# A change to a kernel

A Trainium2 kernel in raw Bass. Each change is traced through the code before it is run; then its result is given, and at the end why.

## The inputs

The reference program's inputs, by name, type and shape:

~~~text
x: float32 [4, 256, 256]
ctx_2048: float32 [4, 256, 256]
itok_BxS_0_1023: int32 [4, 256]
g_xattn: float32 [1]
g_ffn: float32 [1]
L0_xattn_W_kvc: float32 [256, 64]
L0_xattn_W_dq: float32 [256, 96]
L0_xattn_W_uq: float32 [96, 2048]
L0_xattn_W_qr: float32 [96, 1024]
L0_xattn_W_uk: float32 [64, 2048]
L0_xattn_W_kr: float32 [64, 64]
L0_xattn_W_uv: float32 [64, 2048]
L0_xattn_W_o: float32 [2048, 256]
L0_ffn_w1: float32 [1024, 256]
L0_ffn_b1: float32 [1024]
L0_ffn_ln_g: float32 [1024]
L0_ffn_ln_b: float32 [1024]
L0_ffn_w2: float32 [256, 1024]
L0_ffn_b2: float32 [256]
~~~

## The kernel

This version passes the check below. Parts that the changes do not touch are left out, as marked.

~~~python
from contextlib import ExitStack
import numpy as np
import concourse.bass as bass
from concourse import mybir
B, S, D = 4, 256, 256
H, HD, R = 16, 128, 64
KVC, QC = 64, 96
INNER = 1024
LOOKBACK = 8
P = 128
TILES = S // P
DC = D // P
IC = INNER // P
PAIRS = H // 2
GROUP = 4
STEPS = H // GROUP
F = B * TILES
N = F * STEPS
AHEAD = 2
SCALE = float(1.0 / np.sqrt(np.float32(HD + R)))
NEG = -1e30
# ... lines 22 to 24 left out
EYE, IOTA, COS, SIN, CONSTS = 0, P, P + S, P + 3 * S, P + 4 * S
def shape_constants():
    half = R // 2
    freq = (np.float32(1.0) / np.float32(10000.0) ** (np.arange(half, dtype=np.float32) / np.float32(half)))
    ang = np.arange(S, dtype=np.float32)[None, :] * freq.astype(np.float32)[:, None]
    cos, sin = np.cos(ang).astype(np.float32), np.sin(ang).astype(np.float32)
    one = np.ones((KVC, S), np.float32)
    c = np.zeros((P, CONSTS), np.float32)
    c[:, EYE:EYE + P] = np.eye(P, dtype=np.float32)
    c[:, IOTA:IOTA + S] = np.arange(S, dtype=np.float32)[None, :] + LOOKBACK / 2
    c[:, COS:COS + S] = np.concatenate([one, cos, cos])
    c[:, COS + S:COS + 2 * S] = np.concatenate([cos, cos, one])
    c[:, SIN:SIN + S] = np.concatenate([-sin, sin, -sin, sin])
    return c
def build(nc, x, ctx_kv, itok, g_xattn, g_ffn, W_kvc, W_dq, W_uq, W_qr, W_uk, W_kr, W_uv, W_o,
          w1, b1, ln_g, ln_b, w2, b2, consts, out):
    fp32, bf16, i32 = mybir.dt.float32, mybir.dt.bfloat16, mybir.dt.int32
    ALU, ACT, AX = mybir.AluOpType, mybir.ActivationFunctionType, mybir.AxisListType
    KT = S // P
    with ExitStack() as stack:
        def sb(name, shape, dt=fp32):
            return stack.enter_context(nc.sbuf_tensor(name, shape, dt))
        def ps(name, shape, dt=fp32):
            return stack.enter_context(nc.psum_tensor(name, shape, dt))
        def sem(name):
            return stack.enter_context(nc.semaphore(name))
        x_all = sb("x_all", [P, F, D])
        ctx_all = sb("ctx_all", [P, F, D])
# ... lines 53 to 62 stand in the diff
        w2_sb = sb("w2_sb", [P, DC, INNER])
        b1_bc = sb("b1_bc", [P, INNER])
        g_bc = sb("g_bc", [P, INNER])
        lb_bc = sb("lb_bc", [P, INNER])
        b2_bc = sb("b2_bc", [P, D])
        gates = sb("gates", [P, 2])
        wuk = wuk_wuv[0:KVC, :, :]
        wuqT = sb("wuqT", [HD, 2, 4, QC])
        wukT = sb("wukT", [HD, 2, 4, KVC])
# ... lines 72 to 79 stand in the diff
        w1q = sb("w1q", [P, IC * D], bf16)
        w2q = sb("w2q", [P, DC * INNER], bf16)
        eye_b = sb("eye_b", [P, P], bf16)
        ones = sb("ones", [P, P])
        half_neg = sb("half_neg", [P, F])
        eps = sb("eps", [P, F])
        inv_inner = sb("inv_inner", [P, 1])
# ... lines 87 to 103 stand in the diff
        a_mv = sb("a_mv", [P, F, 2])
# ... lines 105 to 111 stand in the diff
        turned = sb("turned", [P, 2, S])
        prob = prob_room[:, :].rearrange("p (n h s) -> p n h s", n=2, h=GROUP)
        probT = probT_room[:, :].rearrange("p (n t h s) -> p n t h s", n=2, t=KT, h=GROUP)
        neg_max = sb("neg_max", [P, 2, GROUP])
        rsum = sb("rsum", [P, 2, GROUP])
        lat = sb("lat", [P, 2, GROUP, KVC])
        latT = sb("latT", [P, PAIRS, P])
# ... lines 119 to 122 left out
        xqT = sb("xqT", [P, DC, P], bf16)
# ... lines 124 to 136 left out
            return x_small[:, i:i + 1]
        def hs(i):
            return h_small[:, i:i + 1]
        bank_pair = ps("bank_pair", [P, 512])
        bank_swap = ps("bank_swap", [P, 512])
        bank_score = ps("bank_score", [P, 2, 512])
        bank_prob = ps("bank_prob", [P, 512])
# ... lines 144 to 150 stand in the diff
        mask_made = sem("mask_made")
        far_ready = sem("far_ready")
        far_turned = sem("far_turned")
# ... lines 154 to 159 stand in the diff
        xn_ready = sem("xn_ready")
        xT_ready = sem("xT_ready")
        xT_copied = sem("xT_copied")
        cT_ready = sem("cT_ready")
        cT_copied = sem("cT_copied")
        qc_ready = sem("qc_ready")
        qc_copied = sem("qc_copied")
        kvc_ready = sem("kvc_ready")
        kvc_copied = sem("kvc_copied")
        kvk_ready = sem("kvk_ready")
        kvk_copied = sem("kvk_copied")
# ... lines 171 to 183 left out
        pair_ready = sem("pair_ready")
        pair_turned = sem("pair_turned")
        pair_half = sem("pair_half")
        pair_done = sem("pair_done")
# ... lines 188 to 221 left out
        eye = cst[:, EYE:EYE + P]
        iota = cst[:, IOTA:IOTA + S]
        cos_tab = cst[:, COS:COS + 2 * S].rearrange("p (e s) -> p e s", e=2)
        sin_tab = cst[:, SIN:SIN + S]
# ... lines 226 to 233 left out
        def choose(eng, main):
# ... lines 235 to 238 left out
            with eng.Else():
                main(KT)
        LEAD = 3
        def run_tiles(eng, body, before=lambda f: None):
# ... lines 243 to 246 left out
            with eng.Fori(LEAD, F - 1) as f:
                before(f)
                body(f)
            for f in range(F - 1, F + LEAD):
                before(f)
                body(f)
        def there(f, lag):
            return not known(f) or 0 <= f - lag < F
# ... lines 255 to 260 stand in the diff
            def load(dst, src, name):
                sp.dma_start(dst, src).then_inc(in_sems[name], 16)
            x_v = x.rearrange("b (t p) d -> p (b t) d", p=P)
# ... lines 264 to 274 stand in the diff
            out_v = out.rearrange("b (t p) d -> (b t) p d", p=P)
            with sp.Fori(0, F) as f:
                sp.wait_ge(y_done, f + 1)
                sp.dma_start(out_v[bass.ds(f, 1), :, :].rearrange("o p d -> p (o d)"), y[:, :]).then_inc(out_stored, 16)
            sp.wait_ge(out_stored, 16 * F)
# ... lines 280 to 315 stand in the diff
            for k in range(AHEAD):
                add_rope_step(0, k)
            links = {"base": 0, "n": 0}
            def link(ins):
                links["n"] += 1
                ins.then_inc(pool_link, 1)
                pool.wait_ge(pool_link, links["base"] + links["n"])
            def small(dst, a, b, op):
                return nc.gpsimd.tensor_tensor(dst, a, b, op)
            pow_half, eps1 = half_neg[:, 0:1], eps[:, 0:1]
            def feed_forward(f, k):
                if k == 1 and there(f, 3):
                    pool.wait_ge(h_sumsq, f - 2)
                    link(small(hs(MS), hs(SQ), inv_inner[:, :], ALU.mult))
                    link(small(hs(MS), hs(MS), eps1, ALU.add))
                    small(hs(RRMS), hs(MS), pow_half, ALU.pow).then_inc(h_rrms, 1)
                if k == 2 and there(f, 1):
                    pool.wait_ge(x_moments, f)
                    link(small(xs(VAR), x_mv[:, 1:2], eps1, ALU.add))
                    small(xs(RSTD), xs(VAR), pow_half, ALU.pow).then_inc(x_rstd, 1)
                    pool.wait_ge(x_rstd, f)
                    link(small(xs(SQ), xs(RSTD), xs(RSTD), ALU.mult))
                    link(small(xs(MS), xs(SQ), x_mv[:, 1:2], ALU.mult))
                    link(small(xs(MS), xs(MS), eps1, ALU.add))
                    small(xs(RRMS), xs(MS), pow_half, ALU.pow).then_inc(x_rrms, 1)
                if k == 3 and there(f, 2):
                    pool.wait_ge(h_moments, f - 1)
                    link(small(hs(VAR), h_mv[:, 1:2], eps1, ALU.add))
                    small(hs(RSTD), hs(VAR), pow_half, ALU.pow).then_inc(h_rstd, 1)
            LINKS = 7
            def before(f):
# ... lines 347 to 349 left out
                if known(f):
                    if f == F - 1:
                        links["base"], links["n"] = links["start"] + (F - 1 - LEAD) * LINKS, 0
# ... lines 353 to 357 left out
                        add_rope_step(*ahead(f, k))
                    feed_forward(f, k)
                assert known(f) or links["n"] == LINKS, links["n"]
            run_tiles(pool, body, before)
        @block.scalar
        def _(act):
            def load(dst, src, name):
# ... lines 365 to 397 stand in the diff
                    act.wait_ge(fold_ready, i - 1)
# ... lines 399 to 404 stand in the diff
                    nc.scalar.copy(wuvT[:, 8 * k:8 * k + 8, :],
                                   bank_ff[:, k, :].rearrange("p (h c) -> p h c", h=8)).then_inc(wuvT_copied, 1)
                if known(f) and f == 1:
                    act.wait_ge(wqT_ready, k + 1)
                    src = bank_ff[:, 1, :].bitcast(bf16)
                    dst = w1T[:, k, :] if k < 2 else w2T[:, 4 * (k - 2):4 * (k - 1), :]
                    if k >= 2:
                        src = src.rearrange("p (c n) -> p c n", c=4)
                    nc.scalar.copy(dst, src).then_inc(wqT_copied, 1)
            def feed_forward_start(f, k):
                if k == 0 and there(f, 2):
                    act.wait_ge(xqT_ready, f - 1)
                    nc.scalar.activation(xqT[:, :, :], bank_ff[:, 1, 0:D].rearrange("p (c s) -> p c s", c=DC),
                                         ACT.Copy, bias=-MAGIC).then_inc(xqT_copied, 1)
                if k == 3 and there(f, 3):
                    copy_h(f, 1)
            def copy_h(f, r):
                act.wait_ge(hqT_ready, 2 * (f - 3) + r + 1)
                nc.scalar.activation(hqT[:, 4 * r:4 * r + 4, :], bank_ff[:, 1 - r, :].rearrange("p (c s) -> p c s", c=4),
                                     ACT.Copy, bias=-MAGIC).then_inc(hqT_copied, 1)
# ... lines 425 to 432 left out
            def sum_squares(f):
                act.wait_ge(h_ready, f - 2)
                nc.scalar.activation(junk[:, :], h[:, :], ACT.Square, accum_out=hs(SQ)).then_inc(h_sumsq, 1)
            def copy_latT(f, k):
# ... lines 437 to 440 left out
                nc.scalar.copy(latT[:, 2 * k:2 * k + 2, :],
                               bank_lat[:, 0:2 * P].rearrange("p (j s) -> p j s", j=2)).then_inc(latT_copied, 1)
            def copy_probT(f, k, kts):
# ... lines 444 to 446 left out
                for kt in range(kts):
                    act.wait_ge(probT_ready, n * kts + kt + 1)
                    nc.scalar.copy(probT[:, k % 2, kt, :, :],
                                   bank_prob[:, :].rearrange("p (h s) -> p h s", h=GROUP)).then_inc(probT_copied, 1)
            def exponentials(f, k, kts):
# ... lines 452 to 456 left out
                for j in range(GROUP):
                    last = nc.scalar.activation(prob[:, k % 2, j, 0:kts * P], src[:, j, :], ACT.Exp,
                                                bias=neg_max[:, k % 2, j:j + 1])
                last.then_inc(exp_done, 1)
            def main(kts):
                def body(f):
                    for k in range(STEPS):
# ... lines 464 to 470 left out
                        if not known(f) or f < F:
                            exponentials(f, k, kts)
                        prepare(f, k)
                        feed_forward_end(f, k)
                run_tiles(act, body)
            choose(act, main)
# ... lines 477 to 532 stand in the diff
                    pe.wait_ge(wt_copied, i)
                for j in range(4):
                    nc.tensor.transpose(bank_score[:, 0, j * QC:(j + 1) * QC], wuq[:, 4 * i + j, :], eye[0:QC, 0:QC])
                    last = nc.tensor.transpose(bank_score[:, 1, j * KVC:(j + 1) * KVC], wuk[:, 4 * i + j, :], eye[0:KVC, 0:KVC])
                last.then_inc(wt_ready, 1)
            transpose_weights(0)
            for i in range(H // 4):
                if i + 1 < H // 4:
                    transpose_weights(i + 1)
                pe.wait_ge(wt_copied, i + 1)
                if i:
                    pe.wait_ge(fold_copied, i)
                for j in range(4):
                    last = nc.tensor.matmul(bank_prob[0:QC, j * KVC:(j + 1) * KVC], wuqT[:, i % 2, j, :], wukT[:, i % 2, j, :],
                                            start=True, stop=True)
                last.then_inc(fold_ready, 1)
            pe.wait_ge(far_ready, 1)
            pe.wait_ge(kvk_copied, B)
            nc.tensor.matmul(bank_ff[0:1, 0, 0:P], farthest[:, 0:1], eye, start=True, stop=True).then_inc(far_turned, 1)
            def project(f, k):
                s = B + step_no(f, k)
                pe.wait_ge(pair_turned, s)
                src = qcT[:, bass.ds(f * P, P)]
                for j in range(2):
                    for e in range(2):
                        nc.tensor.matmul(bank_pair[:, (2 * j + e) * P:(2 * j + e + 1) * P], wcat[:, 2 * k + j, e, :], src,
                                         start=True, stop=True)
                for j in range(2):
                    last = nc.tensor.matmul(bank_swap[:, j * P:(j + 1) * P], wswap[:, 2 * k + j, :], src, start=True, stop=True)
                last.then_inc(pair_ready, 1)
            pe.wait_ge(wcopies, 1)
            pe.wait_ge(fold_copied, H // 4)
            for k in range(AHEAD):
                project(0, k)
            def prepare_mid(f, k):
                if known(f) and f == 0 and k == 0:
                    pe.wait_ge(in_sems["wuv"], 16)
                    pe.wait_ge(wide_ready, 1)
                    for i in range(H // 8):
                        for j in range(8):
                            last = nc.tensor.transpose(bank_ff[:, i, j * KVC:(j + 1) * KVC], wuk_wuv[KVC:P, 8 * i + j, :],
                                                       eye[KVC:P, KVC:P])
                        last.then_inc(wuvT_ready, 1)
            def prepare_end(f, k):
                if known(f) and f == 0:
                    if k == 1:
                        pe.wait_ge(in_sems["wo"], 16)
                        pe.wait_ge(wuvT_copied, 2)
                    if k in (1, 2):
                        for i in (2 * k - 2, 2 * k - 1):
                            if i >= 2:
                                pe.wait_ge(m_copied, i - 1)
                            for j in range(4):
                                hh = 4 * i + j
                                last = nc.tensor.matmul(bank_ff[(j % 2) * KVC:(j % 2 + 1) * KVC, i % 2, (j // 2) * D:(j // 2 + 1) * D],
                                                        wuvT[:, hh, :], wo[:, hh, :], start=True, stop=True)
                            last.then_inc(m_ready, 1)
                    if k == 3:
                        pe.wait_ge(wabs_ready, 1)
                        pe.wait_ge(m_copied, H // 4)
                        nc.tensor.matmul(bank_ff[:, 1, 0:2], ones[:, :], wabs[:, :], start=True, stop=True).then_inc(wtot_ready, 1)
            def transpose_ternary(f, k):
                if known(f) and f == 1:
# ... lines 596 to 598 left out
                    dst = bank_ff[:, 1, :].bitcast(bf16)
                    for j in range(8):
# ... lines 601 to 605 left out
                        last = nc.tensor.transpose(dst[:, j * P:(j + 1) * P], src, eye_b[:, :])
                    last.then_inc(wqT_ready, 1)
            def scores(f, k, kts):
# ... lines 609 to 612 left out
                pe.wait_ge(pair_done, B + n + 1)
                per = GROUP // kts
                b = f // TILES
                for i in range(kts):
                    bank = bank_score[:, k % 2 if kts == 1 else i, :]
                    nc.tensor.matmul(bank.rearrange("p (h s) -> p h s", h=per), eye_b[:, :],
                                     mask[:, bass.ds(f, 1), 0:kts * P].broadcast_to([P, per, kts * P]),
                                     start=True, stop=False, skip_group_check=True)
                    for j in range(per):
                        hh = per * i + j
                        last = nc.tensor.matmul(bank[:, j * kts * P:(j + 1) * kts * P],
                                                qcat[:, k, hh // 2, hh % 2, :], kcat[:, b, hh % 2, 0:kts * P],
                                                start=False, stop=(j == per - 1), skip_group_check=True)
                last.then_inc(score_ready, 1)
            def transpose_probs(f, k, kts):
                n = step_no(f, k)
                pe.wait_ge(exp_done, n + 1)
                for kt in range(kts):
                    if not (known(n) and n * kts + kt == 0):
                        pe.wait_ge(probT_copied, n * kts + kt)
                    for j in range(GROUP):
                        last = nc.tensor.transpose(bank_prob[:, j * P:(j + 1) * P], prob[:, k % 2, j, kt * P:(kt + 1) * P], eye)
                    last.then_inc(probT_ready, 1)
            def values(f, k, kts):
                n = step_no(f, k)
                b = f // TILES
# ... lines 639 to 641 left out
                for j in range(GROUP):
                    for kt in range(kts):
                        last = nc.tensor.matmul(bank_lat[:, j * (KVC + 1):(j + 1) * (KVC + 1)], probT[:, k % 2, kt, j, :],
                                                kvc1[:, b * KT + kt, :], start=(kt == 0), stop=(kt == kts - 1))
                last.then_inc(lat_ready, 1)
            def transpose_lat(f, k):
                pe.wait_ge(lat_done, step_no(f, k) + 1)
                for j in range(2):
                    last = nc.tensor.transpose(bank_lat[:, j * P:(j + 1) * P],
                                               lat[:, k % 2, 2 * j:2 * j + 2, :].rearrange("p h c -> p (h c)"), eye)
                last.then_inc(latT_ready, 1)
            def attn_out(c):
                pe.wait_ge(latT_copied, (c + 1) * STEPS)
                if known(c) and c == 0:
                    pe.wait_ge(m_copied, H // 4)
                else:
                    pe.wait_ge(z_done, c)
                for j in range(PAIRS):
                    last = nc.tensor.matmul(bank_ff[:, 0, 0:D], latT[:, j, :], m_sb[:, j, :],
                                            start=(j == 0), stop=(j == PAIRS - 1))
                last.then_inc(attn_ready, 1)
            def transpose_x(c):
# ... lines 664 to 666 left out
                for j in range(DC):
                    last = nc.tensor.transpose(bank_ff[:, 1, j * P:(j + 1) * P], xl[:, j * P:(j + 1) * P], eye)
                last.then_inc(xqT_ready, 1)
            def up(c):
# ... lines 671 to 673 left out
                for half in range(2):
                    for j in range(DC):
                        last = nc.tensor.matmul(bank_ff[:, half, :], xqT[:, j, :], w1T[:, j, half * 512:(half + 1) * 512],
                                                start=(j == 0), stop=(j == DC - 1))
                last.then_inc(up_ready, 1)
            def transpose_h(c, r, f):
                if r:
                    if there(f, 1):
                        pe.wait_ge(x1_done, f)
                    else:
                        pe.wait_ge(z_done, c + 1 if c + 1 == F else c + 2)
                else:
                    pe.wait_ge(hq_ready, c + 1)
                    pe.wait_ge(z_done, F if known(c) and c + 2 > F else c + 2)
                for j in range(4):
                    last = nc.tensor.transpose(bank_ff[:, 1 - r, j * P:(j + 1) * P], h[:, (4 * r + j) * P:(4 * r + j + 1) * P], eye)
                last.then_inc(hqT_ready, 1)
            def down(c):
                pe.wait_ge(hqT_copied, 2 * c + 2)
                for j in range(IC):
                    last = nc.tensor.matmul(bank_ff[:, 0, 0:D], hqT[:, j, :], w2T[:, j, :], start=(j == 0), stop=(j == IC - 1))
# ... lines 695 to 709 left out
            def main(kts):
                def body(f):
                    for k in range(STEPS):
# ... lines 713 to 715 left out
                        if not known(f) or f < F:
# ... lines 717 to 736 left out
        def _(dve):
            links = {"base": 0, "n": 0}
            def link(ins):
                links["n"] += 1
                ins.then_inc(dve_link, 1)
                dve.wait_ge(dve_link, links["base"] + links["n"])
# ... lines 743 to 746 left out
            nc.vector.memset(kvc1[:, :, KVC:KVC + 1], 1.0)
            dve.wait_ge(in_sems["eye"], 16)
            nc.vector.tensor_copy(eye_b[:, :], eye).then_inc(consts_made, 1)
            def input_moments(i, lo, hi):
                dve.wait_ge(in_sems["x0" if lo == 0 else "x1"], 16)
                for f in range(lo, hi):
                    last = nc.vector.bn_stats(a_stats[:, f, :], x_all[:, f, :])
                link(last)
                for f in range(lo, hi):
                    last = nc.vector.bn_aggr(a_mv[:, f, :], a_stats[:, f, :])
                link(last)
                nc.vector.tensor_scalar(a_var[:, lo:hi], a_mv[:, lo:hi, 1], EPS, None, ALU.add).then_inc(a_var_ready, 1)
            def input_norm(i, lo, hi):
                dve.wait_ge(a_root_ready, i + 1)
                for f in range(lo, hi):
# ... lines 762 to 805 stand in the diff
                nc.vector.tensor_copy(wcat[:, 2 * i:2 * i + 2, 0, 0:KVC], src[:, :, 0, :])
                nc.vector.tensor_copy(wcat[:, 2 * i:2 * i + 2, 1, R:P], src[:, :, 1, :]).then_inc(fold_copied, 1)
            dve.wait_ge(far_turned, 1)
            link(nc.vector.tensor_reduce(farthest[0:1, 1:2], bank_ff[0:1, 0, 0:P], AX.X, ALU.max))
            nc.vector.tensor_scalar(wide[:, :], farthest[0:1, 1:2], mid * mid, None, ALU.is_gt).then_inc(wide_ready, 1)
            def turn_step(f, k):
                s = B + step_no(f, k)
                at = (f % TILES) * P
                cos = cos_tab[:, :, bass.ds(at, P)].unsqueeze(1).broadcast_to([P, 2, 2, P])
                sin = sin_tab[:, bass.ds(at, P)].unsqueeze(1).broadcast_to([P, 2, P])
                dve.wait_ge(pair_ready, s + 1)
                if not (known(f) and f == 0):
                    dve.wait_ge(score_ready, step_no(f, k) - STEPS + 1)
                nc.vector.tensor_tensor(qcat[:, k, :, :, :], bank_pair[:, :].rearrange("p (j e s) -> p j e s", j=2, e=2),
                                        cos, ALU.mult)
                dve.wait_ge(pair_done, B if known(f) and step_no(f, k) < 2 else s - 1)
                nc.vector.tensor_tensor(turned[:, k % 2, :].rearrange("p (j s) -> p j s", j=2),
                                        bank_swap[:, 0:S].rearrange("p (j s) -> p j s", j=2), sin, ALU.mult).then_inc(pair_turned, 1)
            for k in range(AHEAD):
                turn_step(0, k)
            def prepare(f, k):
                if not known(f):
                    return
                if f == 0 and k == 0:
                    dve.wait_ge(in_sems["w1"], 16)
                    nc.vector.tensor_reduce(wabs[:, 0:1], w1_sb[:, :, :], AX.XY, ALU.add, apply_absolute_value=True)
                if f == 0 and k in (1, 2):
                    for i in (2 * k - 2, 2 * k - 1):
                        dve.wait_ge(m_ready, i + 1)
                        nc.vector.tensor_copy(m_sb[:, 2 * i:2 * i + 2, :],
                                              bank_ff[:, i % 2, :].rearrange("p (j n) -> p j n", j=2)).then_inc(m_copied, 1)
                if f == 0 and k == 2:
                    dve.wait_ge(in_sems["w2"], 16)
                    nc.vector.tensor_reduce(wabs[:, 1:2], w2_sb[:, :, :], AX.XY, ALU.add,
                                            apply_absolute_value=True).then_inc(wabs_ready, 1)
                if f == 0 and k == 3:
                    dve.wait_ge(wtot_ready, 1)
                    link(nc.vector.tensor_scalar(wmean[:, :], bank_ff[:, 1, 0:2], 1.0 / (INNER * D), 1e-5, ALU.mult, ALU.max))
                    link(nc.vector.reciprocal(winv[:, :], wmean[:, :]))
                    ternary(0, w1_sb[:, :, :].rearrange("p c n -> p (c n)"), w1q)
                if f == 1 and k == 0:
                    ternary(1, w2_sb[:, :, :].rearrange("p c n -> p (c n)"), w2q)
            def ternary(i, src, dst):
                link(nc.vector.tensor_scalar(src, src, winv[:, i:i + 1], 1.0, ALU.mult, ALU.min))
                link(nc.vector.tensor_scalar(src, src, -1.0, MAGIC, ALU.max, ALU.add))
                nc.vector.tensor_scalar(dst[:, :], src, MAGIC, None, ALU.subtract).then_inc(wq_ready, 1)
            def quantise(src, small, layer, root, count, deq, ready):
# ... lines 853 to 856 left out
                link(nc.vector.tensor_scalar(small(YMAX), small(AMAX), small(RRMS), 1e-5, ALU.mult, ALU.max))
                nc.vector.tensor_scalar(deq, small(YMAX), 1.0 / QMAX, wmean[:, layer:layer + 1], ALU.mult, ALU.mult)
                link(nc.vector.reciprocal(small(YINV), small(YMAX)))
                link(nc.vector.tensor_scalar(small(QMUL), small(YINV), QMAX, small(RRMS), ALU.mult, ALU.mult))
                nc.vector.tensor_scalar(src, src, small(QMUL), MAGIC, ALU.mult, ALU.add).then_inc(ready, 1)
            def take_wait():
                nc.vector.memset(pad[:, :], 0.0)
            def layer_norm_h(f):
                if True:
                    dve.wait_ge(h_rstd, f - 2)
                    link(nc.vector.scalar_tensor_tensor(h[:, :], z[:, :], h_mv[:, 0:1], g_bc[:, :], ALU.subtract, ALU.mult))
                    nc.vector.scalar_tensor_tensor(h[:, :], h[:, :], hs(RSTD), lb_bc[:, :], ALU.mult, ALU.add).then_inc(h_ready, 1)
                pass
            def feed_forward_first(f, k):
                if k == 1 and there(f, 2):
                    dve.wait_ge(up_ready, f - 1)
                    for half in range(2):
                        last = nc.vector.scalar_tensor_tensor(z[:, half * 512:(half + 1) * 512], bank_ff[:, half, :],
                                                              x_deq[:, 0:1], b1_bc[:, half * 512:(half + 1) * 512],
                                                              ALU.mult, ALU.add)
                    last.then_inc(z_done, 1)
            def feed_forward(f, k):
# ... lines 879 to 883 left out
                if k == 2 and there(f, 1):
                    x1 = x_all[:, f - 1, :]
                    dve.wait_ge(attn_ready, f)
                    nc.vector.scalar_tensor_tensor(x1, bank_ff[:, 0, 0:D], tgate[:, 0:1], x1, ALU.mult, ALU.add).then_inc(x1_done, 1)
                    dve.wait_ge(x1_done, f)
                    take_wait()
                    link(nc.vector.bn_stats(x_stats[:, :], x1))
# ... lines 891 to 893 left out
                    link(nc.vector.tensor_scalar(xl[:, :], x1, x_mv[:, 0:1], xs(RSTD), ALU.subtract, ALU.mult))
                    quantise(xl[:, :], xs, 0, x_rrms, f, x_deq[:, 0:1], xq_ready)
                if k == 3 and there(f, 2):
# ... lines 897 to 899 left out
                    link(last)
                    take_wait()
                    nc.vector.bn_aggr(h_mv[:, :], h_stats[:, :]).then_inc(h_moments, 1)
                if k == 3 and there(f, 3):
                    dve.wait_ge(down_ready, f - 2)
                    link(nc.vector.scalar_tensor_tensor(ytmp[:, :], bank_ff[:, 0, 0:D], h_deq[:, 0:1], b2_bc[:, :],
                                                        ALU.mult, ALU.add))
                    if not (known(f) and f == 3):
                        dve.wait_ge(out_stored, 16 * (f - 3))
                    nc.vector.scalar_tensor_tensor(y[:, :], ytmp[:, :], tgate[:, 1:2], x_all[:, f - 3, :],
                                                   ALU.mult, ALU.add).then_inc(y_done, 1)
# ... lines 911 to 917 left out
            def normalise(f, k):
                n = step_no(f, k)
                dve.wait_ge(lat_ready, n + 1)
                src = bank_lat[:, 0:GROUP * (KVC + 1)].rearrange("p (h c) -> p h c", h=GROUP)
                nc.vector.reciprocal(rsum[:, k % 2, :], src[:, :, KVC]).then_inc(rsum_done, 1)
# ... lines 923 to 925 left out
                nc.vector.tensor_tensor(lat[:, k % 2, :, :], src[:, :, 0:KVC],
                                        rsum[:, k % 2, :].unsqueeze(2).broadcast_to([P, GROUP, KVC]),
                                        ALU.mult).then_inc(lat_done, 1)
            dve.wait_ge(gates_done, 1)
            for name in ("b1", "b2", "g", "lb"):
                dve.wait_ge(in_sems[name], 16)
            LINKS = 13
            so_far = links["n"]
            def main(kts):
                links["base"], links["n"] = so_far, 0
                def before(f):
# ... lines 937 to 940 left out
                    elif f == F - 1:
                        links["base"], links["n"] = links["start"] + (F - 1 - LEAD) * LINKS, 0
                def body(f):
                    for k in range(STEPS):
                        n = step_no(f, k)
                        feed_forward_first(f, k)
                        if not known(f) or f < F:
# ... lines 948 to 957 left out
_INS = ['x', 'ctx_2048', 'itok_BxS_0_1023', 'g_xattn', 'g_ffn', 'L0_xattn_W_kvc', 'L0_xattn_W_dq',
# ... lines 959 to 978 left out
~~~

## The check

Each version is built for the chip and then run in the instruction-level simulator with its race detector on. The run must end, and the outputs must be finite and agree with the reference within bounds. A version can fail by a data race, a semaphore race, a deadlock, NaN or inf, wrong values, a read of memory that it has not written, or a refusal by the build. The simulator fills memory that was never written with NaN and refuses most reads of bytes that still belong to an earlier tile.

## Change 1, to the kernel above

~~~diff
--- before.py
+++ after.py
@@ -53,10 +53,9 @@
         seg_i = sb("seg_i", [P, F], i32)
         cst = sb("cst", [P, CONSTS])
         wdq = sb("wdq", [P, DC, QC])
-        wkvc = sb("wkvc", [P, DC, KVC])
-        wkr = sb("wkr", [KVC, R])
+        wkvc = sb("wkvc", [P, DC, 2, KVC])
+        wkr = sb("wkr", [KVC, 2, R])
         wuq = sb("wuq", [QC, H, HD])
-        wqr = sb("wqr", [QC, H, R])
         wuk_wuv = sb("wuk_wuv", [P, H, HD])
         wo = sb("wo", [HD, H, D])
         w1_sb = sb("w1_sb", [P, IC, D])
@@ -72,8 +71,7 @@
         wuvT = sb("wuvT", [HD, H, KVC])
         wcat = sb("wcat", [QC, PAIRS, 2, P])
         wswap = sb("wswap", [QC, PAIRS, P])
-        kcat_w = sb("kcat_w", [KVC, 2, P])
-        kswap_w = sb("kswap_w", [KVC, P])
+        wkr_swap = sb("wkr_swap", [KVC, 2, R])
         m_sb = sb("m_sb", [P, PAIRS, D])
         w1T = sb("w1T", [P, DC, INNER], bf16)
         w2T = sb("w2T", [P, IC, D], bf16)
@@ -87,17 +85,16 @@
         pad = sb("pad", [P, 1])
         mask = sb("mask", [P, F, S], bf16)
         seg_f = sb("seg_f", [P, F])
+        neg_seg = sb("neg_seg", [P, F])
         far = sb("far", [P, F])
         farthest = sb("farthest", [P, 2])
         wide = sb("wide", [1, 1], i32)
-        dist = sb("dist", [P, 2, S])
         tgate = sb("tgate", [P, 2])
         wabs = sb("wabs", [P, 2])
         wmean = sb("wmean", [P, 2])
         winv = sb("winv", [P, 2])
         prob_room = sb("prob_room", [P, 2 * GROUP * KT * P])
-        xnT = prob_room[:, 0:DC * S].rearrange("p (c s) -> p c s", c=DC)
-        ctxT = prob_room[:, DC * S:2 * DC * S].rearrange("p (c s) -> p c s", c=DC)
+        xnT, ctxT = (prob_room[:, o:o + 2 * DC * S].rearrange("p (n c s) -> p n c s", n=2, c=DC) for o in (0, 2 * DC * S))
         probT_room = sb("probT_room", [P, 2 * KT * GROUP * P])
         xn = probT_room[:, :].rearrange("p (f n) -> p f n", f=F)
         a_stats = sb("a_stats", [P, F, 6])
@@ -105,7 +102,6 @@
         a_var = sb("a_var", [P, F])
         a_root = sb("a_root", [P, F])
         qcT = sb("qcT", [QC, B * S])
-        kvcT = sb("kvcT", [KVC, S])
         kcat = sb("kcat", [P, B, 2, S])
         kvc1 = sb("kvc1", [P, B * KT, KVC + 1])
         qcat = sb("qcat", [P, STEPS, 2, 2, P])
@@ -144,7 +140,7 @@
         bank_lat = ps("bank_lat", [P, 512])
         bank_ff = ps("bank_ff", [P, 2, 512])
         in_sems = {n: sem("in_" + n) for n in (
-            "x0", "x1", "ctx0", "ctx1", "seg", "eye", "rope", "wdq", "wkvc", "wkr", "wuq", "wqr", "wuk", "wuv",
+            "x0", "x1", "ctx0", "ctx1", "seg", "eye", "rope", "wdq", "wkvc", "wkr", "wuq", "wqr0", "wqr1", "wuk", "wuv",
             "wo", "w1", "w2", "b1", "g", "lb", "b2", "gate0", "gate1")}
         out_stored = sem("out_stored")
         consts_made = sem("consts_made")
@@ -154,6 +150,8 @@
         wide_ready = sem("wide_ready")
         kweights = sem("kweights")
         wcopies = sem("wcopies")
+        seg_ready = sem("seg_ready")
+        dist_ready = sem("dist_ready")
         gates_done = sem("gates_done")
         a_var_ready = sem("a_var_ready")
         a_root_ready = sem("a_root_ready")
@@ -255,6 +253,10 @@
         def score_banks(k, kts):
             banks = bank_score[:, k % 2, :] if kts == 1 else bank_score[:, :, :].rearrange("p i s -> p (i s)")
             return banks.rearrange("p (h s) -> p h s", h=GROUP)
+        def input_banks(b):
+            return bank_score if b % 2 == 0 else bank_ff
+        def square_dist(i):
+            return (z if i < F // 2 else h)[:, i % (F // 2) * S:(i % (F // 2) + 1) * S]
         block = stack.enter_context(nc.Block())
         @block.sync
         def _(sp):
@@ -264,11 +266,20 @@
             load(cst[:, 0:COS], consts[:, 0:COS], "eye")
             load(x_all[:, 0:TILES, :], x_v[:, 0:TILES, :], "x0")
             load(wdq[:, :, :], W_dq.rearrange("(c p) n -> p c n", p=P), "wdq")
+            load(cst[:, COS:CONSTS], consts[:, COS:CONSTS], "rope")
             load(x_all[:, TILES:F, :], x_v[:, TILES:F, :], "x1")
+            wqr_pair = W_qr.rearrange("k (j e n) -> k j e n", e=2, n=R)
+            load(wcat[:, :, 0, KVC:P], wqr_pair[:, :, 0, :], "wqr0")
+            load(wcat[:, :, 1, 0:R], wqr_pair[:, :, 1, :], "wqr1")
             load(wuq[:, :, :], W_uq.rearrange("k (h n) -> k h n", h=H), "wuq")
             load(wuk, W_uk.rearrange("k (h n) -> k h n", h=H), "wuk")
+            load(wuk_wuv[KVC:P, :, :], W_uv.rearrange("k (h n) -> k h n", h=H), "wuv")
             load(wo[:, :, :], W_o.rearrange("(h p) n -> p h n", p=P), "wo")
+            load(gates[:, 0:1], g_xattn.partition_broadcast(P), "gate0")
+            load(gates[:, 1:2], g_ffn.partition_broadcast(P), "gate1")
+            load(w1_sb[:, :, :], w1.rearrange("(c p) n -> p c n", p=P), "w1")
             load(w2_sb[:, :, :], w2.rearrange("(c p) n -> p c n", p=P), "w2")
+            load(b1_bc[:, :], b1.partition_broadcast(P), "b1")
             load(g_bc[:, :], ln_g.partition_broadcast(P), "g")
             load(lb_bc[:, :], ln_b.partition_broadcast(P), "lb")
             load(b2_bc[:, :], b2.partition_broadcast(P), "b2")
@@ -280,36 +291,29 @@
         @block.gpsimd
         def _(pool):
             half = R // 2
-            pool.wait_ge(in_sems["eye"], 16)
-            pool.wait_ge(in_sems["wkr"], 16)
-            nc.gpsimd.tensor_copy(kcat_w[:, 0, 0:KVC], eye[0:KVC, 0:KVC])
-            nc.gpsimd.tensor_copy(kcat_w[:, 0, KVC:P], wkr[:, :])
-            nc.gpsimd.tensor_copy(kcat_w[:, 1, 0:R], wkr[:, :])
-            nc.gpsimd.tensor_copy(kcat_w[:, 1, R:P], eye[0:KVC, 0:KVC])
-            for o in (0, R):
-                nc.gpsimd.tensor_copy(kswap_w[:, o:o + half], wkr[:, half:R])
-                last = nc.gpsimd.tensor_copy(kswap_w[:, o + half:o + R], wkr[:, 0:half])
-            last.then_inc(kweights, 1)
             pool.wait_ge(consts_made, 1)
-            for i, (lo, hi) in enumerate(((0, TILES), (TILES, F))):
+            def input_root(i, lo, hi):
                 pool.wait_ge(a_var_ready, i + 1)
                 nc.gpsimd.tensor_tensor(a_root[:, lo:hi], a_var[:, lo:hi], half_neg[:, lo:hi], ALU.pow).then_inc(a_root_ready, 1)
-            pool.wait_ge(in_sems["wqr"], 16)
-            wqr_pair = wqr[:, :, :].rearrange("k (j e) n -> k j e n", e=2)
-            nc.gpsimd.tensor_copy(wcat[:, :, 0, KVC:P], wqr_pair[:, :, 0, :])
-            nc.gpsimd.tensor_copy(wcat[:, :, 1, 0:R], wqr_pair[:, :, 1, :])
-            for o, e in ((0, 1), (R, 0)):
-                nc.gpsimd.tensor_copy(wswap[:, :, o:o + half], wqr_pair[:, :, e, half:R])
-                last = nc.gpsimd.tensor_copy(wswap[:, :, o + half:o + R], wqr_pair[:, :, e, 0:half])
-            last.then_inc(wcopies, 1)
+            input_root(0, 0, TILES)
+            pool.wait_ge(in_sems["wkvc"], 16)
+            nc.gpsimd.tensor_copy(wkvc[:, :, 1, :], wkvc[:, :, 0, :]).then_inc(kweights, 1)
+            pool.wait_ge(in_sems["wkr"], 16)
+            for e in range(2):
+                nc.gpsimd.tensor_copy(wkr_swap[:, e, 0:half], wkr[:, 0, half:R])
+                nc.gpsimd.tensor_copy(wkr_swap[:, e, half:R], wkr[:, 0, 0:half])
+            nc.gpsimd.tensor_copy(wkr[:, 1, :], wkr[:, 0, :]).then_inc(kweights, 1)
+            input_root(1, TILES, F)
             def add_rope(even, odd, add_even, add_odd, s):
                 pool.wait_ge(pair_turned, s + 1)
                 nc.gpsimd.tensor_tensor(odd, odd, add_odd, ALU.add).then_inc(pair_half, 1)
                 pool.wait_ge(pair_half, s + 1)
                 nc.gpsimd.tensor_tensor(even, even, add_even, ALU.add).then_inc(pair_done, 1)
                 pool.wait_ge(pair_done, s + 1)
-            with pool.Fori(0, B) as b:
-                add_rope(kcat[KVC:P, b, 0, :], kcat[0:R, b, 1, :], turned[KVC:P, 0, :], turned[0:R, 0, :], b)
+            with pool.Fori(0, B // 2) as i:
+                for e in range(2):
+                    b = 2 * i + e
+                    add_rope(kcat[KVC:P, b, 0, :], kcat[0:R, b, 1, :], turned[KVC:P, e, :], turned[0:R, e, :], b)
             def add_rope_step(f, k):
                 t = turned[:, k % 2, :].rearrange("p (j s) -> p j s", j=2)
                 add_rope(qcat[KVC:P, k, :, 0, :], qcat[0:R, k, :, 1, :], t[KVC:P, :, :], t[0:R, :, :], B + step_no(f, k))
@@ -365,33 +369,46 @@
                 act.dma_start(dst, src).then_inc(in_sems[name], 16)
             ctx_v = ctx_kv.rearrange("b (t p) d -> p (b t) d", p=P)
             load(ctx_all[:, 0:TILES, :], ctx_v[:, 0:TILES, :], "ctx0")
-            load(wkvc[:, :, :], W_kvc.rearrange("(c p) n -> p c n", p=P), "wkvc")
-            load(wkr[:, :], W_kr, "wkr")
+            load(wkvc[:, :, 0, :], W_kvc.rearrange("(c p) n -> p c n", p=P), "wkvc")
+            load(wkr[:, 0, :], W_kr, "wkr")
             load(ctx_all[:, TILES:F, :], ctx_v[:, TILES:F, :], "ctx1")
-            load(cst[:, COS:CONSTS], consts[:, COS:CONSTS], "rope")
             with nc.allow_non_contiguous_dma(reason="1024 token numbers"):
                 load(seg_i[:, :], itok.rearrange("b (t p) -> p (b t)", p=P), "seg")
-            load(wqr[:, :, :], W_qr.rearrange("k (h n) -> k h n", h=H), "wqr")
-            load(gates[:, 0:1], g_xattn.partition_broadcast(P), "gate0")
-            load(gates[:, 1:2], g_ffn.partition_broadcast(P), "gate1")
-            load(wuk_wuv[KVC:P, :, :], W_uv.rearrange("k (h n) -> k h n", h=H), "wuv")
-            load(w1_sb[:, :, :], w1.rearrange("(c p) n -> p c n", p=P), "w1")
-            load(b1_bc[:, :], b1.partition_broadcast(P), "b1")
-            act.wait_ge(consts_made, 1)
-            for b in range(B):
+            def copy_x(b):
                 act.wait_ge(xT_ready, b + 1)
-                nc.scalar.copy(xnT, bank_score[:, 0, :].rearrange("p (c s) -> p c s", c=DC)).then_inc(xT_copied, 1)
+                if b >= 2:
+                    act.wait_ge(qc_ready, b - 1)
+                nc.scalar.copy(xnT[:, b % 2, :, :], input_banks(b)[:, 0, :].rearrange("p (c s) -> p c s", c=DC)).then_inc(xT_copied, 1)
+            def copy_latents(b):
                 act.wait_ge(kvc_ready, b + 1)
-                nc.scalar.copy(kvcT[:, :], bank_lat[0:KVC, 0:S]).then_inc(kvc_copied, 1)
+                nc.scalar.copy(kcat[0:KVC, b, 0, :], bank_lat[0:KVC, 0:S])
+                nc.scalar.copy(kcat[KVC:P, b, 1, :], bank_lat[KVC:P, 0:S]).then_inc(kvc_copied, 1)
                 act.wait_ge(qc_ready, b + 1)
                 nc.scalar.activation(qcT[:, b * S:(b + 1) * S], bank_prob[0:QC, 0:S], ACT.Copy,
                                      scale=SCALE).then_inc(qc_copied, 1)
+            def copy_keys(b):
                 act.wait_ge(kvk_ready, b + 1)
                 nc.scalar.copy(kvc1[:, b * KT:(b + 1) * KT, 0:KVC],
-                               bank_ff[:, 0, 0:KT * KVC].rearrange("p (t c) -> p t c", t=KT)).then_inc(kvk_copied, 1)
-            act.wait_ge(in_sems["gate0"], 16)
-            act.wait_ge(in_sems["gate1"], 16)
-            nc.scalar.activation(tgate[:, :], gates[:, :], ACT.Tanh).then_inc(gates_done, 1)
+                               bank_lat[:, S:S + KT * KVC].rearrange("p (t c) -> p t c", t=KT)).then_inc(kvk_copied, 1)
+            act.wait_ge(consts_made, 1)
+            copy_x(0)
+            copy_latents(0)
+            for b in range(1, B):
+                copy_x(b)
+                copy_keys(b - 1)
+                if b == 1:
+                    act.wait_ge(seg_ready, 1)
+                    for i in range(F):
+                        last = nc.scalar.activation(square_dist(i), iota, ACT.Square, bias=neg_seg[:, i:i + 1])
+                    last.then_inc(dist_ready, 1)
+                copy_latents(b)
+            copy_keys(B - 1)
+            half = R // 2
+            for e, o in ((1, 0), (0, KVC)):
+                act.wait_ge(in_sems[f"wqr{e}"], 16)
+                nc.scalar.copy(wswap[:, :, o:o + half], wcat[:, :, e, o + half:o + R])
+                last = nc.scalar.copy(wswap[:, :, o + half:o + R], wcat[:, :, e, o:o + half])
+            last.then_inc(wcopies, 1)
             for i in range(H // 4):
                 act.wait_ge(wt_ready, i + 1)
                 if i >= 2:
@@ -399,6 +416,9 @@
                 nc.scalar.copy(wuqT[:, i % 2, :, :], bank_score[:, 0, 0:4 * QC].rearrange("p (h c) -> p h c", h=4))
                 nc.scalar.copy(wukT[:, i % 2, :, :],
                                bank_score[:, 1, 0:4 * KVC].rearrange("p (h c) -> p h c", h=4)).then_inc(wt_copied, 1)
+            act.wait_ge(in_sems["gate0"], 16)
+            act.wait_ge(in_sems["gate1"], 16)
+            nc.scalar.activation(tgate[:, :], gates[:, :], ACT.Tanh).then_inc(gates_done, 1)
             def prepare(f, k):
                 if known(f) and f == 0 and k < 2:
                     act.wait_ge(wuvT_ready, k + 1)
@@ -477,56 +497,66 @@
         @block.tensor
         def _(pe):
             pe.wait_ge(in_sems["eye"], 16)
-            for b in range(B):
+            def transpose_inputs(b):
+                banks = input_banks(b)
                 pe.wait_ge(in_sems["ctx0" if b == 0 else "ctx1"], 16)
-                if b:
-                    pe.wait_ge(cT_copied, b)
+                if b >= 2:
+                    pe.wait_ge(cT_copied, b - 1)
                 for t in range(TILES):
                     for c in range(DC):
-                        last = nc.tensor.transpose(bank_score[:, 1, c * S + t * P:c * S + (t + 1) * P],
+                        last = nc.tensor.transpose(banks[:, 1, c * S + t * P:c * S + (t + 1) * P],
                                                    ctx_all[:, b * TILES + t, c * P:(c + 1) * P], eye)
                 last.then_inc(cT_ready, 1)
                 pe.wait_ge(xn_ready, 1 if b == 0 else 2)
-                if b:
-                    pe.wait_ge(xT_copied, b)
+                if b >= 2:
+                    pe.wait_ge(xT_copied, b - 1)
                 for t in range(TILES):
                     for c in range(DC):
-                        last = nc.tensor.transpose(bank_score[:, 0, c * S + t * P:c * S + (t + 1) * P],
+                        last = nc.tensor.transpose(banks[:, 0, c * S + t * P:c * S + (t + 1) * P],
                                                    xn[:, b * TILES + t, c * P:(c + 1) * P], eye)
                 last.then_inc(xT_ready, 1)
-                if b == 0:
-                    pe.wait_ge(in_sems["wkvc"], 16)
-                    pe.wait_ge(in_sems["wdq"], 16)
+            def latents(b):
                 pe.wait_ge(cT_copied, b + 1)
                 if b:
                     pe.wait_ge(kvc_copied, b)
+                else:
+                    pe.wait_ge(kweights, 1)
+                    pe.wait_ge(in_sems["wdq"], 16)
                 for c in range(DC):
-                    last = nc.tensor.matmul(bank_lat[0:KVC, 0:S], wkvc[:, c, :], ctxT[:, c, :], start=(c == 0), stop=(c == DC - 1))
+                    last = nc.tensor.matmul(bank_lat[:, 0:S], wkvc[:, c, :, :].rearrange("p e n -> p (e n)"), ctxT[:, b % 2, c, :],
+                                            start=(c == 0), stop=(c == DC - 1))
                 last.then_inc(kvc_ready, 1)
                 pe.wait_ge(xT_copied, b + 1)
                 if b:
                     pe.wait_ge(qc_copied, b)
                 for c in range(DC):
-                    last = nc.tensor.matmul(bank_prob[0:QC, 0:S], wdq[:, c, :], xnT[:, c, :], start=(c == 0), stop=(c == DC - 1))
+                    last = nc.tensor.matmul(bank_prob[0:QC, 0:S], wdq[:, c, :], xnT[:, b % 2, c, :], start=(c == 0), stop=(c == DC - 1))
                 last.then_inc(qc_ready, 1)
+            def keys(b):
                 pe.wait_ge(kvc_copied, b + 1)
                 if b:
                     pe.wait_ge(pair_turned, b)
                 else:
-                    pe.wait_ge(kweights, 1)
-                for e in range(2):
-                    nc.tensor.matmul(bank_pair[:, e * S:(e + 1) * S], kcat_w[:, e, :], kvcT[:, :], start=True, stop=True)
-                nc.tensor.matmul(bank_swap[:, 0:S], kswap_w[:, :], kvcT[:, :], start=True, stop=True).then_inc(pair_ready, 1)
+                    pe.wait_ge(kweights, 2)
+                kvcT = kcat[0:KVC, b, 0, :]
+                nc.tensor.matmul(bank_pair[:, 0:S], wkr[:, :, :].rearrange("k e n -> k (e n)"), kvcT, start=True, stop=True)
+                nc.tensor.matmul(bank_swap[:, 0:S], wkr_swap[:, :, :].rearrange("k e n -> k (e n)"), kvcT,
+                                 start=True, stop=True).then_inc(pair_ready, 1)
                 if b:
                     pe.wait_ge(kvk_copied, b)
                 for kt in range(KT):
-                    last = nc.tensor.transpose(bank_ff[:, 0, kt * KVC:(kt + 1) * KVC], kvcT[:, kt * P:(kt + 1) * P],
+                    last = nc.tensor.transpose(bank_lat[:, S + kt * KVC:S + (kt + 1) * KVC], kcat[0:KVC, b, 0, kt * P:(kt + 1) * P],
                                                eye[0:KVC, 0:KVC])
                 last.then_inc(kvk_ready, 1)
+            transpose_inputs(0)
+            latents(0)
+            for b in range(1, B):
+                transpose_inputs(b)
+                keys(b - 1)
+                latents(b)
+            keys(B - 1)
             pe.wait_ge(in_sems["wuq"], 16)
             pe.wait_ge(in_sems["wuk"], 16)
-            pe.wait_ge(xT_copied, B)
-            pe.wait_ge(cT_copied, B)
             pe.wait_ge(qc_copied, B)
             def transpose_weights(i):
                 if i:
@@ -762,44 +792,42 @@
                     last = nc.vector.tensor_scalar(xn[:, f, :], x_all[:, f, :], a_mv[:, f, 0:1], a_root[:, f:f + 1],
                                                    ALU.subtract, ALU.mult)
                 last.then_inc(xn_ready, 1)
-            def turn(dst, cos, swapped, sin, slot, s):
-                dve.wait_ge(pair_ready, s + 1)
-                nc.vector.tensor_tensor(dst, bank_pair[:, :], cos, ALU.mult)
-                nc.vector.tensor_tensor(turned[:, slot, :].rearrange("p (j s) -> p j s", j=2) if len(sin.shape) == 3 else turned[:, slot, :],
-                                        swapped, sin, ALU.mult).then_inc(pair_turned, 1)
-            def input_keys(b):
+            def copy_ctx(b):
                 dve.wait_ge(cT_ready, b + 1)
-                if b:
-                    dve.wait_ge(kvc_ready, b)
-                nc.vector.tensor_copy(ctxT, bank_score[:, 1, :].rearrange("p (c s) -> p c s", c=DC)).then_inc(cT_copied, 1)
+                if b >= 2:
+                    dve.wait_ge(kvc_ready, b - 1)
+                nc.vector.tensor_copy(ctxT[:, b % 2, :, :],
+                                      input_banks(b)[:, 1, :].rearrange("p (c s) -> p c s", c=DC)).then_inc(cT_copied, 1)
             def turn_keys(b):
                 dve.wait_ge(pair_ready, b + 1)
-                nc.vector.tensor_tensor(kcat[:, b, :, :], bank_pair[:, :].rearrange("p (e s) -> p e s", e=2), cos_tab, ALU.mult)
-                if b:
-                    dve.wait_ge(pair_done, b)
-                nc.vector.tensor_tensor(turned[:, 0, :], bank_swap[:, 0:S], sin_tab, ALU.mult).then_inc(pair_turned, 1)
+                nc.vector.tensor_tensor(kcat[KVC:P, b, 0, :], bank_pair[KVC:P, 0:S], cos_tab[KVC:P, 0, :], ALU.mult)
+                nc.vector.tensor_tensor(kcat[0:R, b, 1, :], bank_pair[0:R, 0:S], cos_tab[0:R, 1, :], ALU.mult)
+                if b >= 2:
+                    dve.wait_ge(pair_done, b - 1)
+                nc.vector.tensor_tensor(turned[:, b % 2, :], bank_swap[:, 0:S], sin_tab, ALU.mult).then_inc(pair_turned, 1)
             input_moments(0, 0, TILES)
             input_norm(0, 0, TILES)
-            input_keys(0)
+            copy_ctx(0)
             input_moments(1, TILES, F)
-            dve.wait_ge(in_sems["rope"], 16)
-            turn_keys(0)
-            input_norm(1, TILES, F)
-            for b in range(1, B):
-                input_keys(b)
-                turn_keys(b)
             mid = (P - 1) / 2
             dve.wait_ge(in_sems["seg"], 16)
             link(nc.vector.tensor_copy(seg_f[:, :], seg_i[:, :]))
+            nc.vector.tensor_scalar(neg_seg[:, :], seg_f[:, :], -1.0, None, ALU.mult).then_inc(seg_ready, 1)
             link(nc.vector.tensor_scalar(far[:, :], seg_f[:, :], mid, None, ALU.subtract))
             link(nc.vector.tensor_tensor(far[:, :], far[:, :], far[:, :], ALU.mult))
             nc.vector.tensor_reduce(farthest[:, 0:1], far[:, :], AX.X, ALU.max).then_inc(far_ready, 1)
-            for i in range(F):
-                d = dist[:, i % 2, :]
-                link(nc.vector.tensor_scalar(d, iota, seg_f[:, i:i + 1], None, ALU.subtract))
-                link(nc.vector.tensor_tensor(d, d, d, ALU.mult))
-                last = nc.vector.tensor_scalar(mask[:, i, :], d, (LOOKBACK / 2) ** 2, NEG, ALU.is_gt, ALU.mult)
+            input_norm(1, TILES, F)
+            dve.wait_ge(in_sems["rope"], 16)
+            for b in range(1, B):
+                copy_ctx(b)
+                turn_keys(b - 1)
+            dve.wait_ge(dist_ready, 1)
+            for i, room in enumerate((z, h)):
+                last = nc.vector.tensor_scalar(mask[:, i * F // 2:(i + 1) * F // 2, :],
+                                               room[:, :].rearrange("p (f s) -> p f s", s=S),
+                                               (LOOKBACK / 2) ** 2, NEG, ALU.is_gt, ALU.mult)
             last.then_inc(mask_made, 1)
+            turn_keys(B - 1)
             for i in range(H // 4):
                 dve.wait_ge(fold_ready, i + 1)
                 src = bank_prob[0:QC, 0:4 * KVC].rearrange("k (j e c) -> k j e c", e=2, c=KVC)
~~~

### Trace

**Step 1. The hunks, in order.**
- Buffers: `wkvc` [P,2,2,64], `wkr` [64,2,64], new `wkr_swap` and `neg_seg`. `wqr`, `kcat_w`, `kswap_w`, `dist` and `kvcT` go. `xnT` and `ctxT` get two slots in `prob_room`.
- Semaphores: `wqr` splits into `wqr0`/`wqr1`; `seg_ready` and `dist_ready` are new.
- Helpers: `input_banks(b)` alternates `bank_score` and `bank_ff`; `square_dist(i)` uses `z` and `h`.
- Sync queue: takes rope, the `wcat` halves, wuv, gates, w1 and b1.
- Pool: doubles `wkvc` and `wkr`, fills `wkr_swap`, runs two roots, walks the key loop in pairs.
- Scalar: writes latents straight into `kcat`, copies keys from `bank_lat[:, S:]`, squares the distances, fills `wswap`.
- Tensor: split into `transpose_inputs`, `latents`, `keys`; key transposes move from `bank_ff` to `bank_lat`.
- Vector: `copy_ctx`, reordered mask work, half-width `turn_keys`.

**Step 2. Room and shapes.** `prob_room` has 2*4*2*128 = 2048 columns. The views take 0..1024 and 1024..2048, each 2*2*256. SBUF shrinks per partition: removals are 4096+1024+512+2048+1024 bytes, additions 512+256+512+32. `z` is sliced to 1024 columns by its halves and `h` by `(4 * r + j)`, so four 256-column squares fit in each. No PSUM tensor is added.

**Step 3. Is the new key algebra the same?** The stationary `wkr` flattened is [64,128], two copies, so `bank_pair[:, 0:S]` carries raw rope keys on partitions 0..63 and 64..127. `kcat[KVC:P, b, 0]` takes the upper half times `cos_tab[KVC:P, 0]` and `kcat[0:R, b, 1]` the lower half times `cos_tab[0:R, 1]`. The old identity columns multiplied by `one` are replaced by Scalar copies from the doubled `wkvc`, lower half to e=0 and upper half to e=1. `wkr_swap` repeats the old half-swap. Values agree.

**Step 4. `wcat` and `wswap`.** For (e=1, o=0), `wswap[0:32]` receives `wcat[..,1,32:64]`, which is odd-head columns 32..63; for (e=0, o=64), `wswap[64:96]` receives even-head columns 32..63. Both match the old code. `wcopies` follows both `wqr0` and `wqr1` waits, so PE's `pe.wait_ge(wcopies, 1)` also covers the DMA'd parts of `wcat`. The fold writes other columns. Closed.

**Step 5. Weights on Pool.** `kweights` reaches 1 after the `wkvc` copy and 2 after the `wkr` copies. `latents(0)` waits for 1 and `keys(0)` for 2. All the copies stay on partitions of one core each, and each Q7 is FIFO, so the last increment covers the earlier copies.

**Step 6. Double-slot reuse.**
- At b=2, `copy_ctx` waits `kvc_ready` 1, so `latents(0)` has read `ctxT` slot 0; at b=3 it waits for 2.
- `copy_x(2)` waits `qc_ready` 1.
- `transpose_inputs(2)` waits `cT_copied` 1 and `xT_copied` 1 before rewriting `bank_score`; b=3 waits for 2 before rewriting `bank_ff`.
- `turn_keys(2)` waits `pair_done` 1 before rewriting `turned` slot 0.

These counts match.

**Step 7. Could the reorder deadlock?** Vector: moments 0, norm 0 (Pool root 1), `copy_ctx(0)`, moments 1, seg, norm 1 (Pool root 2), then `copy_ctx(1)`, `turn_keys(0)`. PE needs `xn_ready` 2 in `transpose_inputs(1)`, given by norm 1 ahead of any `turn_keys`. Scalar at b=1 needs `seg_ready`, set before norm 1, and `kvk_ready` 1 from `keys(0)`, which needs no Vector turn. Vector waits `dist_ready` after `turn_keys(2)`; Scalar gave it at b=1. The final `turn_keys(3)` needs `keys(3)`, which waits `pair_turned` 3, already given. No cycle.

**Step 8. Mask.** Scalar computes (iota − seg)² with `bias=neg_seg`; `seg_ready` follows the linked `seg_f` and is on the `neg_seg` write. Vector reads `z` then `h` after `dist_ready`, giving mask tiles 0..3 and 4..7. `iota` arrived with "eye", before `consts_made`. This part holds.

**Step 9. What else lives in `bank_lat` now?** One 2 KiB bank holds columns 0..255 for latents and 256..383 for transposed keys. Does anything keep PE off the bank while Scalar reads the keys?

PE order around b=1 is `keys(0)`, then `latents(1)`. `keys(0)` ends with transposes into `bank_lat[:, S + kt * KVC:...]` and `last.then_inc(kvk_ready, 1)`. `latents(1)` then runs `pe.wait_ge(cT_copied, b + 1)`, i.e. 2, and `pe.wait_ge(kvc_copied, b)`, i.e. 1, and starts a matmul into `bank_lat[:, 0:S]`.

Scalar, after `copy_x(1)`, runs `act.wait_ge(kvk_ready, 1)` and reads `bank_lat[:, S:S + KT * KVC]`, then increments `kvk_copied`.

**Step 10. Is there a hidden order?** `cT_copied` 2 comes from Vector's `copy_ctx(1)`, which waits only `cT_ready` 2, given inside `transpose_inputs(1)` before `keys(0)`. `kvc_copied` 1 comes from `copy_latents(0)`, earlier still and already required by `keys(0)`. Neither depends on `copy_keys(0)`. The first PE wait on `kvk_copied` is in `keys(1)`, after all of `latents(1)`. The wait on `xT_copied` 2 between the two matmul groups is met by `copy_x(1)`, before `copy_keys(0)` on Scalar. So nothing orders the read against the write.

Overlap is likely: both waits of `latents(1)` can already be met when `keys(0)` finishes, so PE writes just as `kvk_ready` releases Scalar. Trips 2 and 3 repeat it: `latents(2)` waits `cT_copied` 3 and `kvc_copied` 2, not `kvk_copied` 2.

**Step 11. Do disjoint columns save it?** The matmul writes all 128 partitions, and Scalar reads all 128. The Trainium skill's page "PSUM — Partial Sum Buffer" states that a TensorE write and a ScalarE read in the same bank and quadrant at once raise a collision, even on disjoint columns, with wrong data to the reader. The old key transposes were in `bank_ff`, another bank, where this meeting did not exist. `start=True` clears bits only, so the key data itself is not erased; the fault is the access conflict.

**Step 12. Remaining bank uses.** `keys(b)` writes `bank_lat` only after `kvc_copied` b+1, so the latent reads are ordered. `bank_ff` after b=3 is covered, as `latents(3)` waits `cT_copied` 4 and `xT_copied` 4. The later use of `bank_ff` for `farthest` also waits `kvk_copied` B.

**Step 13. Weighing.** Arithmetic, counts and reuse close. The one open access is `copy_keys(b-1)` against `latents(b)` in `bank_lat`, unordered for b = 1, 2 and 3. The forecast is a data race by PSUM bank conflict, first at b=1; the doubt is whether the detector judges by bank or only by overlapping bytes.

Verdict before the run: it fails with a data race (chance of passing: 27 in 100).

### Result

The version failed with a data race.

~~~text
PsumBankConflict: PSUM bank conflict (core 0): Activation READ(bank_lat) and the earlier PE WRITE(bank_lat) both use PSUM bank 5, partitions 0-31, and nothing orders them: the earlier instruction is PE instruction #26 and engine Activation is only synchronized with PE instructions through #24.
Prior Instruction I-1290 :  PE Matmult out=[dt.float32@bank_lat_set:[[512, 128], [1, 256]]] in=[dt.float32@prob_room_set+1792:[[2048, 128], [1, 256]], dt.float32@wkvc_set+128:[[256, 128], [1, 128]]] start_tensor_calc=False stop_tensor_calc=True tile_size=(128, 128) tile_position=(0, 0)  update:S[kvc_ready]++1
Current Instruction I-424 : ACT TensorCopy wait:S[kvk_ready]>=1 out=[dt.float32@kvc1_set:[[520, 128], [65, 2], [1, 64]]] in=[dt.float32@bank_lat_set+256:[[512, 128], [1, 128]]]  update:S[kvk_copied]++1
~~~

## Trying a fix

Steps 9 to 11 found this fault. PE #26 is the second matmul of `latents(1)` into `bank_lat`, bank 5. Activation's `kvk_ready` wait orders it through #24, the last transpose of `keys(0)`. `latents(b)` therefore has to wait for `kvk_copied` b.

~~~diff
--- before.py
+++ after.py
@@ -520,4 +520,5 @@
                 if b:
                     pe.wait_ge(kvc_copied, b)
+                    pe.wait_ge(kvk_copied, b)
                 else:
                     pe.wait_ge(kweights, 1)
~~~

The wait puts `copy_keys(b - 1)` before the next write to `bank_lat` for b = 1, 2 and 3. Scalar reaches that copy after `copy_x(b)`, whose transposes PE has already issued, and `keys(b - 1)` precedes `latents(b)` on PE, so no cycle arises. The opposite order in the bank is held by `kvc_copied` b + 1 in `keys(b)`. The remaining risk is a second fault, likely in left-out lines, that the first one hid. Chance of passing: 87 in 100.

The patched version passed the check.

The run confirms that the added wait removes the bank conflict and causes no deadlock, and the check shows no second fault; the patched version was not run on a chip. The patch cures the fault and adds no wider order than the shared bank needs. It gives up the overlap of `copy_keys(b - 1)` with the matmuls of `latents(b)`. The later wait for the same `kvk_copied` count in `keys(b)` is now redundant.

## Why change 1 failed

The rule that decides the case comes from the message and the skill page on PSUM: two engines must not meet in one bank within the same 32-partition quadrant, even on disjoint columns. In the kernel before the change the key transposes had another bank, `bank_ff[:, 0, ...]`, so no such wait was needed.

By the skill page, an actual overlap on a chip raises a collision error, and the reader mostly gets wrong data. Not run on a chip.

The trace in hindsight. Steps 9 and 10 decided it, and they hold; step 11 supplied the bank rule. Step 5 errs in one phrase: the copies do not stay on one core each, since they cover 128 partitions (`wkvc`) or 64 (`wkr`, `wkr_swap`), that is eight or four cores. Its conclusion holds, because each core handles its share of them in order. The failing run settles the doubt in step 13: the detector goes by bank and partitions, since columns 0..255 and 256..383 share no byte. The message shows b = 1; the repeats at 2 and 3 follow from the code but are not shown. Step 2 took the widths of `z` and `h` from their uses, their declarations being left out.

To carry over. When a change moves a PSUM result into free columns of a bank that PE also writes for another purpose, check that each read of the result by another engine is ordered with each such write, by a direct wait or through other waits, even where the columns are disjoint. Accesses in different banks, or in different 32-partition quadrants of one bank, do not collide.
